# A change to a kernel

A Trainium2 kernel in raw Bass for eight cores. Each change is traced through the code before it is run; then its result is given, and at the end why.

## The inputs

From the reference program:

~~~python
kernel_name = 'mk_seq_postln_d1_jaxref_1024_6e1247'
def setup_inputs(seed: int = 0):
    np.random.seed(seed)
    _w = jnp.asarray
    def _L0_attn_setup():
        import jax, jax.numpy as jnp
        import numpy as np
        B, L, D = (4, 2048, 1024)
        S = 4096
        DV = 1024
        key = jax.random.key(seed)
        k1, k2, k3 = jax.random.split(key, 3)
        return {'inputs': jax.random.normal(k1, (B, L, D), dtype=jnp.float32), 'key_param_tokens': jax.random.normal(k2, (S, D), dtype=jnp.float32), 'value_param_tokens': jax.random.normal(k3, (S, DV), dtype=jnp.float32)}
    _L0_attn_in = _L0_attn_setup()
    def _L0_ffn_setup():
        import jax, jax.numpy as jnp
        import numpy as np
        B, S, D_MODEL, D_HIDDEN = (4, 2048, 1024, 4096)
        def act_quant(x):
            scale = 127.0 / jnp.clip(jnp.max(jnp.abs(x), axis=-1, keepdims=True), 1e-05)
            return jnp.clip(jnp.round(x * scale), -128, 127) / scale
        def weight_quant(w):
            scale = 1.0 / jnp.clip(jnp.mean(jnp.abs(w)), 1e-05)
            return jnp.clip(jnp.round(w * scale), -1, 1) / scale
        def bit_linear(x, w):
            xq = x + jax.lax.stop_gradient(act_quant(x) - x)
            wq = w + jax.lax.stop_gradient(weight_quant(w) - w)
            return jnp.einsum('bsd,hd->bsh', xq, wq)
        def depthwise_conv1d(x_bcl, w, b):
            y = jax.lax.conv_general_dilated(x_bcl, w, window_strides=(1,), padding=[(1, 1)], dimension_numbers=('NCH', 'OIH', 'NCH'), feature_group_count=x_bcl.shape[1])
            return y + b[None, :, None]
        key = jax.random.key(seed)
        ks = jax.random.split(key, 5)
        lim1 = 1.0 / np.sqrt(D_MODEL)
        lim2 = 1.0 / np.sqrt(D_HIDDEN)
        limc = 1.0 / np.sqrt(3.0)
        return {'x': jax.random.normal(ks[0], (B, S, D_MODEL), dtype=jnp.float32), 'w1': jax.random.uniform(ks[1], (D_HIDDEN, D_MODEL), jnp.float32, -lim1, lim1), 'conv_w': jax.random.uniform(ks[2], (D_HIDDEN, 1, 3), jnp.float32, -limc, limc), 'conv_b': jax.random.uniform(ks[3], (D_HIDDEN,), jnp.float32, -limc, limc), 'w2': jax.random.uniform(ks[4], (D_MODEL, D_HIDDEN), jnp.float32, -lim2, lim2)}
    _L0_ffn_in = _L0_ffn_setup()
    _d = {
        "L0_attn_inputs": _L0_attn_in["inputs"],
        "L0_attn_key_param_tokens": _L0_attn_in["key_param_tokens"],
        "L0_attn_value_param_tokens": _L0_attn_in["value_param_tokens"],
        "L0_ffn_w1": _L0_ffn_in["w1"],
        "L0_ffn_conv_w": _L0_ffn_in["conv_w"],
        "L0_ffn_conv_b": _L0_ffn_in["conv_b"],
        "L0_ffn_w2": _L0_ffn_in["w2"],
    }
    _x0 = _d["L0_attn_inputs"]
    _d["L0_attn_inputs"] = jax.random.normal(jax.random.fold_in(jax.random.key(seed), 1), (16, 2048, 1024), dtype=_x0.dtype)
    del _x0
    return _d
~~~

## The kernel

This version passes the check below. Parts that the changes do not touch are left out, as marked.

~~~python
import contextlib
import numpy as np
import concourse.bass as bass
import concourse.mybir as mybir
from concourse.ap import AP
from concourse.bass_utils import run_bass_kernel_spmd
F32 = mybir.dt.float32
BF16 = mybir.dt.bfloat16
I32 = mybir.dt.int32
I16 = mybir.dt.int16
I8 = mybir.dt.int8
F8 = mybir.dt.float8e4
# ... lines 13 to 17 left out
def W(*items):
    out = []
    for it in items:
        if it is None:
            continue
        if isinstance(it, tuple) and it and all(
                sub is None or isinstance(sub, tuple) for sub in it):
            for sub in it:
                if sub is not None and sub[1] > 0:
                    out.append(sub)
            continue
        s, v = it
        if v > 0:
            out.append((s, v))
    return tuple(out)
TRUNCATE_AT = None
class Sched:
# ... lines 35 to 43 left out
    def cur(self, sem):
        return (sem, self.cnt.get(sem, 0))
# ... lines 46 to 56 left out
    def barrier(self):
        f = W(*[(s, v) for s, v in self.cnt.items()])
        for e in ENGINES:
            self.streams[e].append((f, None, None, self.seq))
        self.seq += 1
# ... lines 62 to 85 left out
def build_core(D=1024, S=4096, H=4096, L=2048, Bc=2):
    TA = 512
    T = Bc * L
    d8, s32, h32 = D // 128, S // 128, H // 128
    nA = T // TA
    nT = TA // 128
    nW = T // TA
    nWq = L // TA
    sqrtS = float(np.float32(np.sqrt(S)))
    ndh = max(1, D // 512)
    dw = D // ndh
    nbn = max(1, D // 512)
    UW = 512
    NWT = 4
    nKc, nVc = 16, 16
    kc_w = S // nKc
# ... lines 102 to 106 left out
    xT_in = nc.dram_tensor("xT", [nA, 128, d8 * TA], F32, kind="ExternalInput").ap()
    kT_in = nc.dram_tensor("kT", [nKc, 128, d8 * kc_w], F32, kind="ExternalInput").ap()
    v_in = nc.dram_tensor("v", [128, s32 * D], F32, kind="ExternalInput").ap()
    w1T_in = nc.dram_tensor("w1T", [D, H], F32, kind="ExternalInput").ap()
    w2T_in = nc.dram_tensor("w2T", [H, D], F32, kind="ExternalInput").ap()
    cwb_in = nc.dram_tensor("cwb", [H, 4], F32, kind="ExternalInput").ap()
    out_hbm = nc.dram_tensor("out", [T, D], F32, kind="ExternalOutput").ap()
    y_sc = nc.dram_tensor("y_sc", [T, D], F32, kind="Internal").ap()
    yqT_sc = nc.dram_tensor("yqT_sc", [D, T], BF16, kind="Internal").ap()
    w1T_sc = nc.dram_tensor("w1T_sc", [D, H], F8, kind="Internal").ap()
# ... lines 117 to 123 stand in the diff
                 + [f"qs{i}" for i in range(2)] + [f"ql{i}" for i in range(2)]
                 + [f"qo{i}" for i in range(2)])
    sems = {s: outer.enter_context(nc.semaphore(s)) for s in sem_names}
    sc = Sched()
    O = sc.op
    pA = outer.enter_context(nc.psum_tensor("pA", [128, 2048], F32))
    pB = outer.enter_context(nc.psum_tensor("pB", [128, 1536], F32))
    pC = pB[:, 1024:1536]
    pDf = outer.enter_context(nc.psum_tensor("pD", [128, 512], F32))
    pD = pDf.bitcast(BF16)
    identb = sbuf("identb", [128, 128], BF16)
    identf = sbuf("identf", [128, 128], F32)
    ones_c = sbuf("ones_c", [128, 1], F32)
    ones_sq = sbuf("ones_sq", [128, 128], F32)
    ry_all = sbuf("ry_all", [128, T // 128], F32)
    R1 = sbuf("R1", [128, 16384], F32)
    R2 = sbuf("R2", [128, 16384], F32)
    R3 = sbuf("R3", [128, 8192], F32)
    mhalf = sbuf("mhalf", [128, 4], F32)
    cwb_sb = sbuf("cwb_sb", [128, h32 * 4], F32)
    wtot = sbuf("wtot", [128, 2], F32)
    wsc = sbuf("wsc", [128, 2], F32)
    mwv = sbuf("mwv", [128, 2], F32)
    m2s_col = sbuf("m2s_col", [128, 1], F32)
    def ident_init(g, buf):
# ... lines 149 to 182 stand in the diff
            W(last["xT"]), "qxT", 16)
    last = {k: None for k in ("xT", "mm1", "pC", "pD", "acc", "rl2", "y", "yqT", "ry", "mm2")}
    pA_free = [None] * 4
    pB_free = [None] * 2
    sq_free = [None] * 2
# ... lines 188 to 193 stand in the diff
        k_ok.append(O("gpsimd", lambda g, c=c: g.dma_start(
            out=KT[:, d8 * kc_w * c:d8 * kc_w * (c + 1)], in_=kT_in[c]),
            (), f"qk{c}", 16))
    O("gpsimd", lambda g: g.memset(identb[:], 0.0), (), "gp")
    O("gpsimd", lambda g: ident_init(g, identb), W(sc.cur("gp")), "gp")
    O("gpsimd", lambda g: g.memset(identf[:], 0.0), (), "gp")
    O("gpsimd", lambda g: ident_init(g, identf), W(sc.cur("gp")), "gp")
    for buf, val in ((ones_c, 1.0), (ones_sq, 1.0), (mhalf, -0.5)):
        O("gpsimd", lambda g, b=buf, v=val: g.memset(b[:], v), (), "gp")
    consts_ok = sc.cur("gp")
# ... lines 204 to 211 left out
    cwb_ok = sc.cur("qc")
# ... lines 213 to 221 left out
    wst = {"ld": 0, "n": 0, "free": [None] * NWT, "qfree": [None] * 2, "scale_ok": None}
    w_ld = {}
    def issue_wload():
# ... lines 225 to 228 left out
        src, _, r, cc, _ = units[u % nU]
# ... lines 230 to 265 left out
    def tern_unit(u):
        b, qb = u % NWT, u % 2
        _, dst, r, cc, col = units[u - nU]
# ... lines 269 to 279 left out
    means = list(range(nU))
    terns = list(range(nU, 2 * nU))
    def wstep(n, on_act=False):
        for _ in range(n):
            if means:
                mean_unit(means.pop(0), on_act)
                if not means:
                    mean_finalize()
            elif terns:
                tern_unit(terns.pop(0))
    def emit_yq(n, q_ok):
        b = n % 2
        for j in range(d8):
            O("tensor", lambda t, j=j, b=b: t.transpose(
                pD[:, 128 * j:128 * (j + 1)],
                yqb[b][:, 128 * j:128 * (j + 1)], identb[:]),
                W(q_ok, last["pD"], consts_ok) if j == 0 else (),
                "pe" if j == d8 - 1 else None)
        yqb_free[b] = sc.cur("pe")
        O("vector", lambda v, b=b: v.tensor_copy(yqT_sb[:], pD[:]),
          W(sc.cur("pe"), yqTs_free[0]), "ve")
        last["pD"] = sc.cur("ve")
        yqTs_free[0] = O("gpsimd", lambda s, n=n, b=b: s.dma_start(
# ... lines 303 to 309 stand in the diff
    for _ in range(NWT):
        issue_wload()
    def kcol(ss, j):
        return d8 * kc_w * (128 * ss // kc_w) + kc_w * j + (128 * ss) % kc_w
    pend_yq = []
    later = []
    def ln1(n, tt, zb, ps, banks, mm_ok, rl2_ok):
        t = {}
        def evac():
# ... lines 319 to 329 left out
        def aggr():
# ... lines 331 to 333 left out
            t["mv"] = sc.cur("ve")
            t["rstd"] = O("gpsimd", lambda g: g.tensor_tensor(
                rstd[:], ve1[:], mhalf[:, 0:1], ALU.pow),
                W(sc.cur("ve"), consts_ok), "gp")
        def norm():
            O("vector", lambda v: v.tensor_scalar(
                z[zb][:], z[zb][:], mv[:, 0:1], rstd[:], ALU.subtract, ALU.mult),
                W(t["rstd"], t["z"], t["mv"]), "ve")
            t["y"] = sc.cur("ve")
# ... lines 343 to 348 stand in the diff
        def scales():
            O("vector", lambda v: v.tensor_scalar(am[:, 0:1], am[:, 0:1], 1e-5, None, ALU.max),
              W(sc.cur("ve")), "ve")
            am_ok = sc.cur("ve")
            O("vector", lambda v: v.reciprocal(am[:, 1:2], am[:, 0:1]), W(am_ok), "ve")
            O("vector", lambda v: v.tensor_scalar(
                ry_all[:, n:n + 1], am[:, 0:1], 1.0 / 127.0, None, ALU.mult),
                W(am_ok), "ve")
            O("vector", lambda v: v.tensor_scalar(am[:, 1:2], am[:, 1:2], 127.0, None, ALU.mult),
# ... lines 358 to 374 left out
    def row_norms():
        for c in range(nT):
            O("tensor", lambda t, c=c: t.matmul(
                pC[:, c:c + 1], acc[:, 128 * c:128 * (c + 1)], ones_c[:],
                start=True, stop=True),
                W(acc_ok, last["pC"], consts_ok) if c == 0 else (),
                "pe" if c == nT - 1 else None)
        last["acc"] = sc.cur("pe")
        O("vector", lambda v: v.tensor_scalar(
            rl2a[:], pC[:, 0:nT], 1.0 / S, None, ALU.mult),
            W(sc.cur("pe"), last["rl2"]), "ve")
        last["pC"] = sc.cur("ve")
        last["rl2"] = O("gpsimd", lambda g: g.tensor_tensor(
# ... lines 388 to 644 stand in the diff
        hb, cb2 = c % 3, c % 3
        O("scalar", lambda s: s.activation(
            ca[cb2][:], htr[hb][:, 0:TA], AF.Identity,
            scale=cwb_sb[:, 4 * c:4 * c + 1], bias=cwb_sb[:, 4 * c + 3:4 * c + 4]),
            W(D1_tok[c], cwb_ok, ca_free[cb2]), "ac")
        a1 = sc.cur("ac")
        if all_vector(c):
            return a1, a1
        O("scalar", lambda s: s.activation(
# ... lines 654 to 662 left out
    def add_taps(c, a1, a2):
        hb, cb2 = c % 3, c % 3
# ... lines 665 to 676 left out
        htr_free[hb] = (d2, a2)
# ... lines 678 to 684 left out
    silu_tok = {}
    def silu(w, c0, nc_):
        edge = hc[:].rearrange("p (c t e) -> p c t e", e=2, t=TA)[
            :, c0 // 2:(c0 + nc_) // 2, 0:TA:TA - 1, :]
        eng, sem = ("vector", "ve") if all_vector(c0 + nc_ - 1) else ("gpsimd", "gp")
        e_ok = O(eng, lambda g: g.tensor_tensor(
            edge, corr_w[:, w, c0 // 2:(c0 + nc_) // 2, :, :], edge, ALU.add),
            W(add_tok[c0 + nc_ - 2], add_tok[c0 + nc_ - 1], hl_ok[c0 + nc_ - 1]), sem)
        silu_tok[c0 + nc_] = O("scalar", lambda s: s.activation(
            hc[:, TA * c0:TA * (c0 + nc_)], hc[:, TA * c0:TA * (c0 + nc_)], AF.Silu),
            W(e_ok), "ac")
    def part_max(c0, nc_, t0, t1, dst):
# ... lines 697 to 703 stand in the diff
    def finals_b(w, red_ok):
# ... lines 705 to 716 stand in the diff
        O("vector", lambda v: v.reciprocal(s24[:], am4[:]), W(am_ok), "ve")
# ... lines 718 to 730 stand in the diff
        hw = TA // 2
        o = hw * half
        src = hcp[:, NG // 2 * g:NG // 2 * (g + 1), :, o:o + hw]
        dst = hq[:].rearrange("p (c t) -> p c t", c=h32)[:, NG * g:NG * (g + 1), o:o + hw]
        O("vector", lambda v, k=k, src=src, o=o: v.tensor_tensor(
            qi[k][:].rearrange("p (c e t) -> p c e t", c=NG // 2, e=2), src,
            pDf[:, o:o + hw].unsqueeze(1).unsqueeze(1).to_broadcast([128, NG // 2, 2, hw]),
            ALU.mult),
            W(s2_ok[w], qi_free[k]), "ve")
        d5 = sc.cur("ve")
# ... lines 741 to 747 stand in the diff
        hq_ok[(w, half, g)] = qi_free[k]
    due = []
    def mm4(w, tt, k):
        pr = tt % 2
        half = tt // 2
        for h in range(ndh):
            O("tensor", lambda t, k=k, h=h, tt=tt, pr=pr: t.matmul(
                pA[:, 1024 * pr + 512 * h:1024 * pr + 512 * (h + 1)],
# ... lines 756 to 763 stand in the diff
                fr[f"hq{half}"] = sc.cur("pe")
            due.extend(ln2(w, tt, sc.cur("pe")))
    def ln2(w, tt, mm_ok):
        n = nT * w + tt
        pr, yb = tt % 2, n % 2
        t = {}
        def evac():
# ... lines 771 to 777 stand in the diff
                O("vector", lambda v, bb=bb: v.bn_stats(
                    bst[:, 6 * bb:6 * (bb + 1)], yw[yb][:, 512 * bb:512 * (bb + 1)]),
                    W(ev), "ve")
        def aggr():
            O("vector", lambda v: v.bn_aggr(mvb[:], bst[:]), W(sc.cur("ve")), "ve")
            t["mv"] = sc.cur("ve")
            O("vector", lambda v: v.tensor_scalar(veb[:], mvb[:, 1:2], 1e-5, None, ALU.add),
              W(t["mv"]), "ve")
            t["rs"] = O("gpsimd", lambda g: g.tensor_tensor(
                rsb[:], veb[:], mhalf[:, 0:1], ALU.pow), W(sc.cur("ve"), fr["rsb"]), "gp")
        def norm():
# ... lines 789 to 796 left out
                out=out_hbm[128 * n:128 * (n + 1), :], in_=yw[yb][:]), W(o_ok), f"qo{yb}", 16)
            if n + 2 < nW * nT:
                load_y(n + 2)
        return [evac, stats, aggr, norm]
    def step_due(n=1):
        for _ in range(n):
            if due:
                due.pop(0)()
    def take(mm, n):
# ... lines 806 to 811 stand in the diff
        if w + 1 == nW:
            take(mm, 8)
            for g in halves:
                quant(w, 1, g)
                take(mm, 8)
                step_due()
            while mm:
                take(mm, 8)
                step_due()
# ... lines 821 to 831 stand in the diff
            m3(w1, c)
            if len(prev) == 2:
                add_taps(*prev.pop(0))
# ... lines 835 to 853 stand in the diff
        add_taps(*prev.pop(0))
        silu(w1, 30, 2)
        if w1 + 1 < nW:
            load_window(w1 + 1)
        step_due()
        part_max(24, 4, 0, TA, pm)
        join_max()
        take(mm, 20)
# ... lines 862 to 868 left out
        d_ok = finals_b(w1, max_ok)
# ... lines 870 to 892 left out
def kernel(L0_attn_inputs, L0_attn_key_param_tokens, L0_attn_value_param_tokens,
# ... lines 894 to 897 left out
    w1 = np.asarray(L0_ffn_w1, dtype=np.float32)
    w2 = np.asarray(L0_ffn_w2, dtype=np.float32)
    S, D = k.shape
# ... lines 901 to 908 left out
    B, L, D = x.shape
# ... lines 910 to 925 left out
~~~

## The check

Each version is built for the chip and then run in the instruction-level simulator with its race detector on. The run must end, and the outputs must be finite and agree with the reference within bounds. A version can fail by a data race, a semaphore race, a deadlock, NaN or inf, wrong values, a read of memory that it has not written, or a refusal by the build. The simulator fills memory that was never written with NaN and refuses most reads of bytes that still belong to an earlier tile.

## Change 1, to the kernel above

~~~diff
--- before.py
+++ after.py
@@ -117,7 +117,7 @@
     w2T_sc = nc.dram_tensor("w2T_sc", [H, D], F8, kind="Internal").ap()
     outer = contextlib.ExitStack()
     sbuf = lambda name, shape, dt=F32: outer.enter_context(nc.sbuf_tensor(name, shape, dt))
-    sem_names = (["pe", "ve", "ac", "gp", "qc", "qxT", "qw1", "qw2", "qt", "qh"]
+    sem_names = (["pe", "ve", "ac", "gp", "qc", "qxT", "qw1", "qw1b", "qw2", "qt", "qh"]
                  + [f"qk{i}" for i in range(nKc)] + [f"qv{i}" for i in range(nVc)]
                  + [f"qx{i}" for i in range(3)] + [f"qy{i}" for i in range(3)]
                  + [f"qq{i}" for i in range(2)] + [f"qg{i}" for i in range(NWT)]
@@ -149,34 +149,61 @@
         return g.affine_select(out=buf[:], in_=buf[:], compare_op=ALU.not_equal,
                                fill=1.0, base=0, pattern=[[-1, 128]],
                                channel_multiplier=1)
-    pa = contextlib.ExitStack()
-    asb = lambda name, shape, dt=F32: pa.enter_context(nc.sbuf_tensor(name, shape, dt))
     KT = R1.bitcast(BF16)
     W8 = R1.bitcast(F8)
     W1T = W8[:, 0:d8 * H]
     W2T = W8[:, d8 * H:d8 * H + h32 * D]
     V_sb = R2.bitcast(BF16)
     g_sb = R3.bitcast(BF16)
-    xT_sb = asb("xT_sb", [128, d8 * TA], BF16)
-    z = [asb(f"z{i}", [128, D], F32) for i in range(3)]
-    qtmp = asb("qtmp", [128, D // 2], F32)
-    yqb = [asb(f"yqb{i}", [128, D], BF16) for i in range(2)]
-    yqT_sb = asb("yqT_sb", [128, D], BF16)
-    sq = [asb(f"sq{i}", [128, TA], F32) for i in range(2)]
-    acc = asb("acc", [128, TA], F32)
-    wtmp = [asb(f"wtmp{i}", [128, UW], F32) for i in range(NWT)]
-    wqi = asb("wqi", [128, UW], I16)
-    wqb = [asb(f"wqb{i}", [128, UW], F8) for i in range(2)]
     nU1 = (d8 * H) // UW
     nU2 = (h32 * D) // UW
-    wsum = asb("wsum", [128, nU1 + nU2], F32)
-    rl2 = asb("rl2", [128, nT], F32)
-    rl2a = asb("rl2a", [128, nT], F32)
-    bnst = asb("bnst", [128, nbn * 6], F32)
-    mv = asb("mv", [128, 2], F32)
-    ve1 = asb("ve1", [128, 1], F32)
-    rstd = asb("rstd", [128, 1], F32)
-    am = asb("am", [128, 2], F32)
+    nH = 2 * (nW - 1)
+    xT_sb = sbuf("xT_sb", [128, d8 * TA], BF16)
+    X = sbuf("X", [128, 4224], F32)
+    Z = sbuf("Z", [128, 5120], F32)
+    Xh, X8 = X.bitcast(I16), X.bitcast(F8)
+    Zb, Z8 = Z.bitcast(BF16), Z.bitcast(I8)
+    sq = [X[:, TA * i:TA * (i + 1)] for i in range(2)]
+    acc = X[:, 1024:1536]
+    wtmp = [X[:, 1536 + UW * i:1536 + UW * (i + 1)] for i in range(NWT)]
+    wqi = Xh[:, 2 * 3584:2 * 3584 + UW]
+    wqb = [X8[:, 4 * 3840 + UW * i:4 * 3840 + UW * (i + 1)] for i in range(2)]
+    wsum = X[:, 4096:4096 + nU1 + nU2]
+    z = [Z[:, D * i:D * (i + 1)] for i in range(3)]
+    qtmp = Z[:, 3072:3584]
+    yqb = [Zb[:, 2 * 3584 + D * i:2 * 3584 + D * (i + 1)] for i in range(2)]
+    yqT_sb = Zb[:, 2 * 4608:2 * 4608 + D]
+    yqTw = xT_sb
+    htr = [X[:, (TA + 2) * i:(TA + 2) * (i + 1)] for i in range(3)]
+    ca = [X[:, 1544 + TA * i:1544 + TA * (i + 1)] for i in range(3)]
+    corr = X[:, 3080:3080 + nW * h32 * 2]
+    S_sb = [X[:, 3592:3592 + TA], Z[:, 4608:5120]]
+    bord = X[:, 4104:4104 + 8 * nH]
+    yw = [Z[:, D * i:D * (i + 1)] for i in range(2)]
+    qi = [Z8[:, 4 * 2048 + 2048 * i:4 * 2048 + 2048 * (i + 1)] for i in range(2)]
+    runmax = Z[:, 3072:3584]
+    pm = Z[:, 3584:4096]
+    ct = Z[:, 4096:4608]
+    diag = pm
+    yqh = sbuf("yqh", [128, d8 * nH], BF16)
+    Sh = sbuf("Sh", [128, nH], F32)
+    shd = sbuf("shd", [128, nH], F32)
+    ryw = sbuf("ryw", [128, T // 128], F32)
+    am4 = sbuf("am4", [128, nT], F32)
+    s24 = sbuf("s24", [128, nT], F32)
+    rh2 = [sbuf(f"rh2{i}", [128, nT], F32) for i in range(2)]
+    bst = sbuf("bst", [128, 12], F32)
+    mvb = sbuf("mvb", [128, 2], F32)
+    veb = sbuf("veb", [128, 1], F32)
+    rsb = sbuf("rsb", [128, 1], F32)
+    nmr = sbuf("nmr", [128, 1], F32)
+    rl2 = sbuf("rl2", [128, nT], F32)
+    rl2a = sbuf("rl2a", [128, nT], F32)
+    bnst = sbuf("bnst", [128, nbn * 6], F32)
+    mv = sbuf("mv", [128, 2], F32)
+    ve1 = sbuf("ve1", [128, 1], F32)
+    rstd = sbuf("rstd", [128, 1], F32)
+    am = sbuf("am", [128, 2], F32)
     def load_xT(i):
         return O("gpsimd", lambda g, i=i: g.dma_start(
             out=xT_sb[:], in_=xT_in[i]),
@@ -188,6 +215,7 @@
     z_free = [None] * 3
     yqb_free = [None] * 2
     yqTs_free = [None]
+    y_st, yqT_st = {}, {}
     xT_ok = load_xT(0)
     k_ok, v_ok = [], []
     for c in range(nKc):
@@ -303,7 +331,7 @@
             out=yqT_sc.rearrange("(j p) t -> p j t", p=128)[:, :, 128 * n:128 * (n + 1)],
             in_=yqT_sb[:].rearrange("p (j t) -> p j t", j=d8)),
             W(sc.cur("ve")), "qq0", 16)
-        last["yqT"] = None
+        yqT_st[n] = yqTs_free[0]
     for n in range(3):
         load_x(n)
     wst["free"] = [v_ok[-1]] * NWT
@@ -343,6 +371,7 @@
             t["st"] = O("gpsimd", lambda s: s.dma_start(
                 out=y_sc[128 * n:128 * (n + 1), :], in_=z[zb][:]),
                 W(t["y"]), f"qy{zb}", 16)
+            y_st[n] = t["st"]
         def maxabs():
             O("vector", lambda v: v.reduce_max(
                 am[:, 0:1], z[zb][:], axis=AX.X, apply_absolute_value=True), W(t["y"]), "ve")
@@ -388,257 +417,162 @@
             rl2[:], rl2a[:], mhalf[:, 0:nT], ALU.pow),
             W(sc.cur("ve"), consts_ok), "gp")
         return last["rl2"]
-    def mm2(dst, tt, h, k, free):
+    def mm2(dst, tt, h, k, free, sig=False):
         O("tensor", lambda t: t.matmul(
             dst, g_sb[:, k * TA + 128 * tt:k * TA + 128 * (tt + 1)],
             V_sb[:, k * D + dw * h:k * D + dw * (h + 1)],
             start=(k == 0), stop=(k == s32 - 1)),
             W(g_ok[k], v_ok[k // vc_n], free if k == 0 else None),
-            "pe" if k == s32 - 1 else None)
-    for i in range(nA):
-        g_ok = []
-        for ss in range(s32):
-            b = ss % 2
-            lo = 512 * b
-            for j in range(d8):
-                O("tensor", lambda t, ss=ss, j=j, lo=lo: t.matmul(
-                    pB[:, lo:lo + TA],
-                    KT[:, kcol(ss, j):kcol(ss, j) + 128],
-                    xT_sb[:, j * TA:(j + 1) * TA],
-                    start=(j == 0), stop=(j == d8 - 1)),
-                    W(xT_ok, k_ok[(128 * ss) // kc_w], pB_free[b]) if j == 0 else (),
-                    "pe" if j == d8 - 1 else None)
-            mm_ok = sc.cur("pe")
-            O("scalar", lambda s, ss=ss, lo=lo: s.activation(
-                g_sb[:, ss * TA:(ss + 1) * TA], pB[:, lo:lo + TA], AF.Gelu),
-                W(mm_ok, last["mm2"] if ss == 0 and i > 0 else None), "ac")
-            pB_free[b] = sc.cur("ac")
-            g_ok.append(sc.cur("ac"))
-            O("scalar", lambda s, ss=ss, b=b: s.activation(
-                sq[b][:], g_sb[:, ss * TA:(ss + 1) * TA], AF.Square),
-                W(sc.cur("ac"), sq_free[b]), "ac")
-            if ss == 0:
-                O("vector", lambda v, b=b: v.tensor_copy(acc[:], sq[b][:]),
-                  W(sc.cur("ac"), last["acc"]), "ve")
-            else:
-                O("vector", lambda v, b=b: v.tensor_tensor(acc[:], acc[:], sq[b][:], ALU.add),
-                  W(sc.cur("ac"), acc_ok), "ve")
-            acc_ok = sc.cur("ve")
-            sq_free[b] = acc_ok
-            if later:
-                later.pop(0)()
-            elif i > 0 and (means or ss % 2 or i == nA - 1):
-                wstep(1)
-            if ss % 8 == 5 and pend_yq:
-                emit_yq(*pend_yq.pop(0))
-        while later:
-            later.pop(0)()
-        last["xT"] = sc.cur("pe")
-        if i + 1 < nA:
-            xT_ok = load_xT(i + 1)
-        if i == 0:
-            places = [(pA[:, 0:512], pA[:, 512:1024]), (pA[:, 1024:1536], pA[:, 1536:2048]),
-                      (pB[:, 0:512], pB[:, 512:1024])]
-            pB_old = (pB_free[0], pB_free[1])
-            m_ok = {}
-            for k in range(s32):
-                for tt in range(3):
-                    for h in range(ndh):
-                        mm2(places[tt][h], tt, h, k, pB_old if tt == 2 else None)
-                    m_ok[tt] = sc.cur("pe")
-                if k == 3:
-                    rl2_ok = row_norms()
-            parts = [ln1(tt, tt, tt, ps, banks, m_ok[tt], rl2_ok) for tt, ps, banks in (
-                (0, pA[:, 0:D], ((pA_free, 0), (pA_free, 1))),
-                (1, pA[:, 1024:1024 + D], ((pA_free, 2), (pA_free, 3))),
-                (2, pB[:, 0:D], ((pB_free, 0), (pB_free, 1))))]
-            for p in parts:
-                p[0]()
-            for step in parts[0][1:]:
-                step()
-            later += parts[1][1:] + parts[2][1:]
-        for tt in range(3 if i == 0 else 0, nT):
-            n = i * nT + tt
-            zb = n % 3
-            b0 = 0 if i == 0 else 2 * (tt % 2)
-            for h in range(ndh):
-                for k in range(s32):
-                    mm2(pA[:, 512 * (b0 + h):512 * (b0 + h) + dw], tt, h, k, pA_free[b0 + h])
-                mm_ok = sc.cur("pe")
-                if h == 0 and len(pend_yq) == 2:
-                    emit_yq(*pend_yq.pop(0))
-                if tt == 0 and h == 0:
-                    rl2_ok = row_norms()
-            steps = ln1(n, tt, zb, pA[:, 512 * b0:512 * b0 + D],
-                        ((pA_free, b0), (pA_free, b0 + 1)), mm_ok, rl2_ok)
-            if tt == nT - 1 and i + 1 < nA:
-                wstep(8, True)
-                later += steps
-                continue
-            for q, step in enumerate(steps):
-                step()
-                if i > 0 and q in (2, 7):
-                    wstep(3 if means else 1 + (q == 2), True)
-        last["mm2"] = sc.cur("pe")
-    wstep(len(terns))
-    while pend_yq:
-        emit_yq(*pend_yq.pop(0))
-    lastmm1 = last["xT"]
-    w1_free = W(lastmm1, wst["qfree"][0], wst["qfree"][1])
-    w1_ok = O("sync", lambda s: s.dma_start(
-        out=W1T[:, 0:d8 * H].rearrange("p (j h) -> p j h", j=d8),
-        in_=w1T_sc.rearrange("(j p) h -> p j h", p=128)), w1_free, "qw1", 16)
-    w2_ok = O("sync", lambda s: s.dma_start(
-        out=W2T[:].rearrange("p (c d) -> p c d", c=h32),
-        in_=w2T_sc.rearrange("(c p) d -> p c d", p=128)), w1_free, "qw2", 16)
-    pa.close()
-    sc.barrier()
+            "pe" if k == s32 - 1 or (sig and k % 2 == 1) else None)
     hc = R2
     hcp = hc[:].rearrange("p (c t e) -> p c e t", c=h32 // 2, e=2)
     hct = hc[:].rearrange("p (c t e) -> p t c e", c=h32 // 2, e=2)
     hq = R3.bitcast(BF16)
-    nH = 2 * (nW - 1)
-    yqTw = sbuf("yqTw", [128, d8 * TA], BF16)
-    yqh = sbuf("yqh", [128, d8 * nH], BF16)
-    corr = sbuf("corr", [128, nW * h32 * 2], F32)
-    Sh = sbuf("Sh", [128, nH], F32)
-    shd = sbuf("shd", [128, nH], F32)
-    ryw = sbuf("ryw", [128, T // 128], F32)
-    S_sb = [sbuf(f"S_sb{i}", [128, TA], F32) for i in range(2)]
-    htr = [sbuf(f"htr{i}", [128, TA + 2], F32) for i in range(3)]
-    ca = [sbuf(f"ca{i}", [128, TA], F32) for i in range(3)]
-    ct = sbuf("ct", [128, TA], F32)
-    runmax = sbuf("runmax", [128, TA], F32)
-    pm = sbuf("pm", [128, TA], F32)
-    diag = pm
-    qi = [sbuf(f"qi{i}", [128, 2048], I8) for i in range(2)]
-    yw = [sbuf(f"yw{i}", [128, D], F32) for i in range(2)]
-    am4 = sbuf("am4", [128, nT], F32)
-    s24 = sbuf("s24", [128, nT], F32)
-    rh2 = [sbuf(f"rh2{i}", [128, nT], F32) for i in range(2)]
-    bst = sbuf("bst", [128, 12], F32)
-    mvb = sbuf("mvb", [128, 2], F32)
-    veb = sbuf("veb", [128, 1], F32)
-    rsb = sbuf("rsb", [128, 1], F32)
-    nmr = sbuf("nmr", [128, 1], F32)
-    fr = {"yqTw": None, "S0": None, "S1": None, "pD": None, "diag": None, "red": None,
+    fr = {"yqTw": None, "S0": None, "S1": None, "diag": None, "red": None,
           "hq0": None, "hq1": None, "nmr": None, "rsb": None, "ct": None}
     ms_free = [None, None, None]
     htr_free = [None] * 3
     ca_free = [None] * 3
     hc_free = [None] * h32
     qi_free = [None] * 2
-    pA_free = [None, None]
     yw_free = [None, None]
     yl = {}
     S_ok, yq_ok, s2_ok, rh2_ok = {}, {}, {}, {}
     hq_ok = {}
     D1_tok, add_tok = {}, {}
+    got = {}
     def load_window(w):
         yq_ok[w] = O("sync", lambda s, w=w: s.dma_start(
             out=yqTw[:].rearrange("p (j t) -> p j t", j=d8),
             in_=yqT_sc.rearrange("(j p) t -> p j t", p=128)[:, :, TA * w:TA * (w + 1)]),
-            W(fr["yqTw"]), "qt", 16)
+            W(fr["yqTw"], yqT_st[nT * w + nT - 1]), "qt", 16)
     def load_y(n):
         yl[n] = O("sync", lambda s, n=n: s.dma_start(
             out=yw[n % 2][:], in_=y_sc[128 * n:128 * (n + 1), :]),
-            W(yw_free[n % 2]), f"ql{n % 2}", 16)
-    def diag_of(src, ready):
+            W(yw_free[n % 2], y_st[n]), f"ql{n % 2}", 16)
+    def load_ffn():
+        fr["yqTw"] = last["xT"]
+        load_window(0)
+        w1v = W1T[:, 0:d8 * H].rearrange("p (j h) -> p j h", j=d8)
+        w1s = w1T_sc.rearrange("(j p) h -> p j h", p=128)
+        w_free = W(last["xT"], wst["qfree"][0], wst["qfree"][1])
+        got["w1"] = [O("sync", lambda s, q=q: s.dma_start(
+            out=w1v[:, :, H // 2 * q:H // 2 * (q + 1)],
+            in_=w1s[:, :, H // 2 * q:H // 2 * (q + 1)]), w_free, ("qw1", "qw1b")[q], 16)
+            for q in range(2)]
+        got["w2"] = O("sync", lambda s: s.dma_start(
+            out=W2T[:].rearrange("p (c d) -> p c d", c=h32),
+            in_=w2T_sc.rearrange("(c p) d -> p c d", p=128)), w_free, "qw2", 16)
+    def diag_of(src, ready, buf):
         O("vector", lambda v: v.tensor_tensor(
-            diag[:].rearrange("p (c t) -> p c t", c=nT),
+            buf[:].rearrange("p (c t) -> p c t", c=nT),
             identf[:].unsqueeze(1).to_broadcast([128, nT, 128]),
             src.unsqueeze(2).to_broadcast([128, nT, 128]), ALU.mult),
-            W(ready, fr["diag"]), "ve")
+            W(ready, fr["diag"], consts_ok), "ve")
         return sc.cur("ve")
-    def rows_to_all(dst_psum, free_tok, ready):
-        fr["diag"] = O("tensor", lambda t: t.matmul(dst_psum, ones_sq[:], diag[:],
+    def rows_to_all(dst_psum, free_tok, ready, buf):
+        fr["diag"] = O("tensor", lambda t: t.matmul(dst_psum, ones_sq[:], buf[:],
                                                     start=True, stop=True),
                        W(ready, free_tok), "pe")
         return fr["diag"]
-    def s_prep_a(w):
-        return diag_of(ryw[:, nT * w:nT * (w + 1)], ryw_ok)
-    def s_prep_b(w, ready):
-        ok = rows_to_all(pDf[:], fr["pD"], ready)
+    def s_prep_a(w, buf):
+        return diag_of(ryw[:, nT * w:nT * (w + 1)], got["ryw"], buf)
+    def s_prep_b(w, ready, buf):
+        ok = rows_to_all(pDf[:], last["pD"], ready, buf)
         S_ok[w] = O("scalar", lambda s: s.activation(S_sb[w % 2][:], pDf[:], AF.Copy),
-                    W(ok, fr[f"S{w % 2}"]), "ac")
-        fr["pD"] = S_ok[w]
-    load_window(0)
-    for n in range(2):
-        load_y(n)
-    for b in range(1, nW):
-        O("sync", lambda s, b=b: s.dma_start(
-            out=yqh[:].rearrange("p (j e) -> p j e", j=d8)[:, :, 2 * b - 2:2 * b],
-            in_=yqT_sc.rearrange("(j p) t -> p j t", p=128)[:, :, TA * b - 1:TA * b + 1]),
-            (), "qh", 16)
-    yqh_ok = sc.cur("qh")
-    O("vector", lambda v: v.tensor_scalar(ryw[:], ry_all[:], mwv[:, 0:1], None, ALU.mult),
-      W(wst["mw_ok"]), "ve")
-    ryw_ok = sc.cur("ve")
-    O("vector", lambda v: v.memset(corr[:], 0.0), (), "ve")
-    for i in range(3):
-        O("vector", lambda v, i=i: v.memset(htr[i][:], 0.0), (), "ve")
-    zero_ok = sc.cur("ve")
-    O("vector", lambda v: v.tensor_scalar(
-        shd[:, 0:nH:2], ryw[:, nT - 1:T // 128 - 1:nT], identf[:, 127:128], None, ALU.mult),
-        W(ryw_ok), "ve")
-    O("vector", lambda v: v.tensor_scalar(
-        shd[:, 1:nH:2], ryw[:, nT:T // 128:nT], identf[:, 0:1], None, ALU.mult),
-        W(ryw_ok), "ve")
-    for b in range(nWq, nW, nWq):
-        O("vector", lambda v, b=b: v.memset(shd[:, 2 * b - 2:2 * b], 0.0),
-          W(sc.cur("ve")), "ve")
-    O("tensor", lambda t: t.matmul(pDf[:, 0:nH], ones_sq[:], shd[:], start=True, stop=True),
-      W(sc.cur("ve")), "pe")
-    O("vector", lambda v: v.tensor_copy(Sh[:], pDf[:, 0:nH]), W(sc.cur("pe")), "ve")
-    sh_ok = sc.cur("ve")
-    fr["pD"] = sh_ok
-    s_prep_b(0, s_prep_a(0))
+                    W(ok, fr[f"S{w % 2}"], yqTs_free[0] if w == 1 else None), "ac")
+        last["pD"] = S_ok[w]
+    def ffn_setup():
+        old = W(last["acc"], wst["qfree"][0], wst["qfree"][1])
+        O("vector", lambda v: v.memset(corr[:], 0.0), old, "ve")
+        for i in range(3):
+            O("vector", lambda v, i=i: v.memset(htr[i][:, 0:TA + 2:TA + 1], 0.0), old, "ve")
+        got["zero"] = sc.cur("ve")
+        scale_rows(0, nT)
+        s_prep_b(0, s_prep_a(0, ca[2]), ca[2])
+    def scale_rows(n0, n1):
+        O("vector", lambda v: v.tensor_scalar(
+            ryw[:, n0:n1], ry_all[:, n0:n1], mwv[:, 0:1], None, ALU.mult),
+            W(wst["mw_ok"], sc.cur("ve")), "ve")
+        got["ryw"] = sc.cur("ve")
+    def borders_setup():
+        for b in range(1, nW):
+            O("sync", lambda s, b=b: s.dma_start(
+                out=yqh[:].rearrange("p (j e) -> p j e", j=d8)[:, :, 2 * b - 2:2 * b],
+                in_=yqT_sc.rearrange("(j p) t -> p j t", p=128)[:, :, TA * b - 1:TA * b + 1]),
+                W(yqT_st[nT * b]), "qh", 16)
+        got["yqh"] = sc.cur("qh")
+        scale_rows(nT, T // 128 - nT + 1)
+        O("vector", lambda v: v.tensor_scalar(
+            shd[:, 0:nH:2], ryw[:, nT - 1:T // 128 - 1:nT], identf[:, 127:128], None,
+            ALU.mult), W(got["ryw"]), "ve")
+        O("vector", lambda v: v.tensor_scalar(
+            shd[:, 1:nH:2], ryw[:, nT:T // 128:nT], identf[:, 0:1], None, ALU.mult),
+            W(got["ryw"]), "ve")
+        for b in range(nWq, nW, nWq):
+            O("vector", lambda v, b=b: v.memset(shd[:, 2 * b - 2:2 * b], 0.0),
+              W(sc.cur("ve")), "ve")
+        O("tensor", lambda t: t.matmul(pDf[:, 0:nH], ones_sq[:], shd[:],
+                                       start=True, stop=True),
+          W(sc.cur("ve"), last["pD"]), "pe")
+        O("vector", lambda v: v.tensor_copy(Sh[:], pDf[:, 0:nH]), W(sc.cur("pe")), "ve")
+        last["pD"] = got["sh"] = sc.cur("ve")
+    def border_mm(o):
+        for c in range(8 * o, 8 * o + 8):
+            for j in range(d8):
+                O("tensor", lambda t, c=c, j=j: t.matmul(
+                    pB[:, 1024 + nH * c:1024 + nH * (c + 1)],
+                    W1T[:, j * H + 128 * c:j * H + 128 * (c + 1)],
+                    yqh[:, j * nH:(j + 1) * nH], start=(j == 0), stop=(j == d8 - 1)),
+                    W(got["yqh"], got["w1"][c // 16], ms_free[2]) if j == 0 else (),
+                    "pe" if j == d8 - 1 else None)
+        got[("hp", o)] = sc.cur("pe")
+    def border_corr(o):
+        hp = pB[:, 1024 + 8 * nH * o:1024 + 8 * nH * (o + 1)].rearrange(
+            "p (c n) -> p c n", c=8)
+        bv = bord[:].rearrange("p (c n) -> p c n", c=8)
+        O("vector", lambda v: v.tensor_tensor(
+            bv, hp, Sh[:].unsqueeze(1).to_broadcast([128, 8, nH]), ALU.mult),
+            W(got[("hp", o)], got["sh"], sc.cur("ve")), "ve")
+        ok = ms_free[2] = sc.cur("ve")
+        cv = corr.rearrange("p (w c e q) -> p e c q w", w=nW, e=2, q=2)
+        tv = cwb_sb[:].rearrange("p (c q k) -> p k c q", q=2, k=4)
+        sv = bord[:].rearrange("p (c q w e) -> p e c q w", q=2, e=2, w=nW - 1)
+        for e, tap, w0 in ((0, 0, 1), (1, 2, 0)):
+            for q in range(2):
+                O("vector", lambda v, e=e, tap=tap, w0=w0, q=q: v.tensor_tensor(
+                    cv[:, e, 4 * o:4 * o + 4, q, w0:w0 + nW - 1], sv[:, e, :, q, :],
+                    tv[:, tap, 4 * o:4 * o + 4, q].unsqueeze(2).to_broadcast(
+                        [128, 4, nW - 1]), ALU.mult),
+                    W(ok, got["zero"], cwb_ok), "ve")
+        for c in range(8 * o, 8 * o + 8):
+            hl_ok[c] = sc.cur("ve")
     hl_ok = [None] * h32
+    win = [0]
     corr_w = corr[:].rearrange("p (w c e q) -> p w c e q", w=nW, e=2, q=2)
     def m3(w, c):
-        b = c % 2
-        lo = 512 * (c % 3)
+        bk = c % (3 if w else 2)
+        lo = 512 * bk
         for j in range(d8):
             O("tensor", lambda t, c=c, j=j, lo=lo: t.matmul(
                 pB[:, lo:lo + TA],
                 W1T[:, j * H + 128 * c:j * H + 128 * (c + 1)],
                 yqTw[:, j * TA:(j + 1) * TA], start=(j == 0), stop=(j == d8 - 1)),
-                W(yq_ok[w], w1_ok, ms_free[c % 3]) if j == 0 else (),
+                W(yq_ok[w], got["w1"][c // 16], ms_free[bk]) if j == 0 else (),
                 "pe" if j == d8 - 1 else None)
         ok = sc.cur("pe")
-        if w == 0:
-            for j in range(d8):
-                O("tensor", lambda t, c=c, j=j: t.matmul(
-                    pA[:, 1024 + 512 * b:1024 + 512 * b + nH],
-                    W1T[:, j * H + 128 * c:j * H + 128 * (c + 1)],
-                    yqh[:, j * nH:(j + 1) * nH], start=(j == 0), stop=(j == d8 - 1)),
-                    W(yqh_ok, hl_ok[c - 2] if c >= 2 else None) if j == 0 else (),
-                    "pe" if j == d8 - 1 else None)
-        hok = sc.cur("pe")
         if c == h32 - 1:
             fr["yqTw"] = ok
         hb = c % 3
         O("vector", lambda v, lo=lo, hb=hb: v.tensor_tensor(
             htr[hb][:, 1:TA + 1], pB[:, lo:lo + TA], S_sb[w % 2][:], ALU.mult),
-            W(ok, S_ok[w], htr_free[hb], zero_ok), "ve")
-        ms_free[c % 3] = sc.cur("ve")
+            W(ok, S_ok[w], htr_free[hb], got["zero"]), "ve")
+        ms_free[bk] = sc.cur("ve")
         D1_tok[c] = sc.cur("ve")
         if c == h32 - 1:
             fr[f"S{w % 2}"] = sc.cur("ve")
-        if w == 0:
-            o = 1024 + 512 * b
-            for e, tap, w0 in ((0, 0, 1), (1, 2, 0)):
-                hl_ok[c] = O("vector", lambda v, c=c, e=e, tap=tap, w0=w0, o=o:
-                             v.scalar_tensor_tensor(
-                                 corr_w[:, w0:w0 + nW - 1, c // 2, e, c % 2],
-                                 pA[:, o + e:o + nH:2],
-                                 cwb_sb[:, 4 * c + tap:4 * c + tap + 1], Sh[:, e:nH:2],
-                                 ALU.mult, ALU.mult),
-                             W(hok, sh_ok, zero_ok, cwb_ok), "ve")
-            if c == h32 - 1:
-                pA_free[1] = sc.cur("ve")
     def tap_mid(c):
-        return c % 3 == 1 and c < h32 - 2
+        return win[0] > 0 and c % 3 == 1 and c < h32 - 2
     def all_vector(c):
         return c == h32 - 1
     def taps(c):
@@ -697,7 +631,7 @@
         O("vector", lambda v: v.tensor_reduce(
             dst[:, t0:t1], hct[:, t0:t1, c0 // 2:(c0 + nc_) // 2, :], axis=AX.XY, op=ALU.max,
             apply_absolute_value=True),
-            W(silu_tok[c0 + nc_], fr["red"], fr["diag"], sc.cur("ve")), "ve")
+            W(silu_tok[c0 + nc_], yqb_free[0], fr["red"], fr["diag"], sc.cur("ve")), "ve")
     def join_max():
         O("vector", lambda v: v.tensor_tensor(runmax[:], pm[:], runmax[:], ALU.max),
           W(sc.cur("ve")), "ve")
@@ -705,12 +639,12 @@
         for c in range(nT):
             O("tensor", lambda t, c=c: t.transpose(
                 pDf[:, 128 * c:128 * (c + 1)], runmax[:, 128 * c:128 * (c + 1)], identf[:]),
-                W(red_ok, fr["pD"]) if c == 0 else (), "pe" if c == nT - 1 else None)
+                W(red_ok, last["pD"]) if c == 0 else (), "pe" if c == nT - 1 else None)
         fr["red"] = sc.cur("pe")
         O("vector", lambda v: v.reduce_max(
             am4[:], pDf[:].rearrange("p (c t) -> p c t", c=nT), axis=AX.X),
             W(sc.cur("pe")), "ve")
-        fr["pD"] = sc.cur("ve")
+        last["pD"] = sc.cur("ve")
         O("vector", lambda v: v.tensor_scalar(am4[:], am4[:], 1e-5, None, ALU.max),
           W(sc.cur("ve")), "ve")
         am_ok = sc.cur("ve")
@@ -718,13 +652,13 @@
         O("vector", lambda v: v.tensor_scalar(s24[:], s24[:], 127.0, None, ALU.mult),
           W(sc.cur("ve")), "ve")
         s24_ok = sc.cur("ve")
-        d_ok = diag_of(s24[:], s24_ok)
+        d_ok = diag_of(s24[:], s24_ok, diag)
         O("vector", lambda v, w=w: v.tensor_scalar(
             rh2[w % 2][:], am4[:], m2s_col[:], None, ALU.mult), W(am_ok), "ve")
         rh2_ok[w] = sc.cur("ve")
         return d_ok
     def finals_c(w, ready):
-        s2_ok[w] = rows_to_all(pDf[:], fr["pD"], ready)
+        s2_ok[w] = rows_to_all(pDf[:], last["pD"], ready, diag)
     NG = 8
     def quant(w, half, g):
         k = (half * (h32 // NG) + g) % 2
@@ -741,7 +675,7 @@
         if half == 1:
             for c in range(NG * g, NG * (g + 1)):
                 hc_free[c] = d5
-            fr["pD"] = d5
+            last["pD"] = d5
         qi_free[k] = O("scalar", lambda s, k=k, dst=dst: s.activation(
             dst, qi[k][:].rearrange("p (c t) -> p c t", c=NG), AF.Copy),
             W(d5, fr[f"hq{half}"]), "ac")
@@ -756,8 +690,8 @@
                 hq[:, TA * k + 128 * tt:TA * k + 128 * (tt + 1)],
                 W2T[:, D * k + dw * h:D * k + dw * (h + 1)],
                 start=(k == 0), stop=(k == h32 - 1)),
-                W(hq_ok[(w, half, k // NG)], w2_ok,
-                  pA_free[pr] if k == 0 else None) if h == 0 else (),
+                W(hq_ok[(w, half, k // NG)], got["w2"],
+                  pA_free[2 * pr] if k == 0 else None) if h == 0 else (),
                 "pe" if k == h32 - 1 and h == ndh - 1 else None)
         if k == h32 - 1:
             if tt % 2 == 1:
@@ -771,7 +705,7 @@
             O("vector", lambda v: v.scalar_tensor_tensor(
                 yw[yb][:], pA[:, 1024 * pr:1024 * pr + D], rh2[w % 2][:, tt:tt + 1], yw[yb][:],
                 ALU.mult, ALU.add), W(mm_ok, rh2_ok[w], yl.pop(n)), "ve")
-            pA_free[pr] = sc.cur("ve")
+            pA_free[2 * pr] = sc.cur("ve")
         def stats():
             ev = sc.cur("ve")
             for bb in range(2):
@@ -806,6 +740,119 @@
         for _ in range(n):
             if mm:
                 mm4(*mm.pop(0))
+    for i in range(nA):
+        g_ok = []
+        for ss in range(s32):
+            b = ss % 2
+            lo = 512 * b
+            for j in range(d8):
+                O("tensor", lambda t, ss=ss, j=j, lo=lo: t.matmul(
+                    pB[:, lo:lo + TA],
+                    KT[:, kcol(ss, j):kcol(ss, j) + 128],
+                    xT_sb[:, j * TA:(j + 1) * TA],
+                    start=(j == 0), stop=(j == d8 - 1)),
+                    W(xT_ok, k_ok[(128 * ss) // kc_w], pB_free[b]) if j == 0 else (),
+                    "pe" if j == d8 - 1 else None)
+            mm_ok = sc.cur("pe")
+            O("scalar", lambda s, ss=ss, lo=lo: s.activation(
+                g_sb[:, ss * TA:(ss + 1) * TA], pB[:, lo:lo + TA], AF.Gelu),
+                W(mm_ok, last["mm2"] if ss == 0 and i > 0 else None), "ac")
+            pB_free[b] = sc.cur("ac")
+            g_ok.append(sc.cur("ac"))
+            O("scalar", lambda s, ss=ss, b=b: s.activation(
+                sq[b][:], g_sb[:, ss * TA:(ss + 1) * TA], AF.Square),
+                W(sc.cur("ac"), sq_free[b]), "ac")
+            if ss == 0:
+                O("vector", lambda v, b=b: v.tensor_copy(acc[:], sq[b][:]),
+                  W(sc.cur("ac"), last["acc"]), "ve")
+            else:
+                O("vector", lambda v, b=b: v.tensor_tensor(acc[:], acc[:], sq[b][:], ALU.add),
+                  W(sc.cur("ac"), acc_ok), "ve")
+            acc_ok = sc.cur("ve")
+            sq_free[b] = acc_ok
+            if later:
+                later.pop(0)()
+            elif i > 0 and (means or ss % 2 or ss % 8 == 0 or i == nA - 1):
+                wstep(1)
+            if ss % 8 == 5 and pend_yq:
+                emit_yq(*pend_yq.pop(0))
+        while later:
+            later.pop(0)()
+        last["xT"] = sc.cur("pe")
+        if i + 1 < nA:
+            xT_ok = load_xT(i + 1)
+        if i == 0:
+            places = [(pA[:, 0:512], pA[:, 512:1024]), (pA[:, 1024:1536], pA[:, 1536:2048]),
+                      (pB[:, 0:512], pB[:, 512:1024])]
+            pB_old = (pB_free[0], pB_free[1])
+            m_ok = {}
+            for k in range(s32):
+                for tt in range(3):
+                    for h in range(ndh):
+                        mm2(places[tt][h], tt, h, k, pB_old if tt == 2 else None)
+                    m_ok[tt] = sc.cur("pe")
+                if k == 3:
+                    rl2_ok = row_norms()
+            parts = [ln1(tt, tt, tt, ps, banks, m_ok[tt], rl2_ok) for tt, ps, banks in (
+                (0, pA[:, 0:D], ((pA_free, 0), (pA_free, 1))),
+                (1, pA[:, 1024:1024 + D], ((pA_free, 2), (pA_free, 3))),
+                (2, pB[:, 0:D], ((pB_free, 0), (pB_free, 1))))]
+            for p in parts:
+                p[0]()
+            for step in parts[0][1:]:
+                step()
+            later += parts[1][1:] + parts[2][1:]
+        if i == nA - 1:
+            wstep(len(terns))
+            load_ffn()
+        for tt in range(3 if i == 0 else 0, nT if i + 1 < nA else 2):
+            n = i * nT + tt
+            zb = n % 3
+            b0 = 0 if i == 0 else 2 * (tt % 2)
+            for h in range(ndh):
+                for k in range(s32):
+                    mm2(pA[:, 512 * (b0 + h):512 * (b0 + h) + dw], tt, h, k, pA_free[b0 + h])
+                mm_ok = sc.cur("pe")
+                if h == 0 and len(pend_yq) == 2:
+                    emit_yq(*pend_yq.pop(0))
+                if tt == 0 and h == 0:
+                    rl2_ok = row_norms()
+                    if i == nA - 1:
+                        ffn_setup()
+            steps = ln1(n, tt, zb, pA[:, 512 * b0:512 * b0 + D],
+                        ((pA_free, b0), (pA_free, b0 + 1)), mm_ok, rl2_ok)
+            if tt == nT - 1 and i + 1 < nA:
+                wstep(8, True)
+                later += steps
+                continue
+            for q, step in enumerate(steps):
+                step()
+                if i > 0 and q in (2, 7):
+                    wstep(3 if means else 1 + (q == 2), True)
+            if i == nA - 1:
+                while pend_yq:
+                    emit_yq(*pend_yq.pop(0))
+        last["mm2"] = sc.cur("pe")
+    tiles = {}
+    def values(k):
+        for tt in (2, 3):
+            for h in range(ndh):
+                b0 = 2 * (tt % 2)
+                mm2(pA[:, 512 * (b0 + h):512 * (b0 + h) + dw], tt, h, k, pA_free[b0 + h],
+                    tt == 3 and h == 1)
+            tiles[tt] = sc.cur("pe")
+        if k == s32 - 1:
+            hc_free[k - 1] = hc_free[k] = fr["hq0"] = fr["hq1"] = sc.cur("pe")
+            for tt in (2, 3):
+                b0 = 2 * (tt % 2)
+                n = (nA - 1) * nT + tt
+                due.extend(ln1(n, tt, n % 3, pA[:, 512 * b0:512 * b0 + D],
+                               ((pA_free, b0), (pA_free, b0 + 1)), tiles[tt], rl2_ok))
+                due.append(lambda: emit_yq(*pend_yq.pop(0)))
+        elif k % 2 == 1:
+            hc_free[k - 1] = hc_free[k] = sc.cur("pe")
+    ms_free[0], ms_free[1], ms_free[2] = pB_free[0], pB_free[1], last["pC"]
+    borders_setup()
     for w in range(-1, nW):
         mm = [(w, tt, k) for tt in range(nT) for k in range(h32)] if w >= 0 else []
         halves = [0, 1, 2, 3] if w >= 0 else []
@@ -821,11 +868,16 @@
             step_due(len(due))
             break
         w1 = w + 1
+        win[0] = w1
+        first = w1 == 0
         prev = []
         if halves:
             quant(w, 1, halves.pop(0))
         for c in range(h32):
-            if c < 4:
+            if first and c < 16:
+                values(2 * c)
+                values(2 * c + 1)
+            elif c < 4:
                 take(mm, 8)
             elif c >= 6 and c % 8 != 7:
                 take(mm, 1)
@@ -835,19 +887,33 @@
             prev.append((c,) + taps(c))
             if c >= 6 and c % 4 == 2:
                 silu(w1, c - 6, 4)
-            if c in (12, 20, 27):
-                part_max(c // 8 * 8 - 8, 8, 0, TA // 2, runmax if c == 12 else pm)
-            if c in (13, 21, 28):
-                part_max(c // 8 * 8 - 8, 8, TA // 2, TA, runmax if c == 13 else pm)
-                if c > 13:
-                    join_max()
+            if first and c in (2, 5, 8, 11):
+                border_mm((c - 2) // 3)
+            if first and c in (3, 6, 9, 12):
+                border_corr((c - 3) // 3)
+            for q, at in enumerate((25, 27, 29) if first else (12, 20, 27)):
+                if c == at:
+                    part_max(8 * q, 8, 0, TA // 2, pm if q else runmax)
+                if c == at + 1:
+                    part_max(8 * q, 8, TA // 2, TA, pm if q else runmax)
+                    if q:
+                        join_max()
+            if first and c == 25:
+                scale_rows(T // 128 - nT + 1, T // 128)
+                yw_free[0], yw_free[1] = z_free[0], z_free[1]
+                qi_free[0] = qi_free[1] = z_free[2]
+                fr["ct"] = yqb_free[1]
+                for n in range(2):
+                    load_y(n)
             if c % 2 == 1 and halves:
                 quant(w, 1, halves.pop(0))
-            if c == 7 and w1 + 1 < nW:
-                s_ready = s_prep_a(w1 + 1)
-            if c == 10 and w1 + 1 < nW:
-                s_prep_b(w1 + 1, s_ready)
-            if 2 <= c < 28:
+            if c == (26 if first else 7) and w1 + 1 < nW:
+                s_ready = s_prep_a(w1 + 1, diag)
+            if c == (27 if first else 10) and w1 + 1 < nW:
+                s_prep_b(w1 + 1, s_ready, diag)
+            if first and c >= 16:
+                step_due(2)
+            elif 2 <= c < 28:
                 step_due()
         silu(w1, 28, 2)
         add_taps(*prev.pop(0))
~~~

### Trace

1. The diff, in order.
 - Semaphore `qw1b` is added.
 - The `pa` pool and `pa.close()` go. Its tensors become slices of X (4224 fp32) and Z (5120 fp32), shared with the FFN buffers, and `yqTw = xT_sb`.
 - `y_st` and `yqT_st` record store tokens.
 - `mm2` gains `sig`.
 - The attention loop moves down, and the w1/w2 loads become `load_ffn`. The barrier at the phase change goes, and with it every cross-engine order it gave.
 - `diag_of`, `rows_to_all`, `s_prep_a` and `s_prep_b` take a buffer.
 - `borders_setup`, `border_mm` and `border_corr` use pC and `bord`.
 - `fr["pD"]` becomes `last["pD"]`, and `part_max` gains `yqb_free[0]`.
 - `values(k)` interleaves the last two attention tiles with window 0.
 - Window 0 moves `part_max` to c = 25..30 and the scale preparation to c = 26 and 27.

2. Space. R1, R2 and R3 take 163840 B, X 16896, Z 20480, `xT_sb` 8192: 209408. The older small tensors, rounded to 32 B, add 2112, and the new list adds 1056: 212576. The Trainium skill's SBUF page gives about 208 KiB usable, 212992 B. The printed tensors fit by a few hundred bytes.

3. Slices of X. `wtmp` is 1536..3584, `wqi` 3584..3840, `wqb` 3840..4096, `wsum` 4096..4224. Over them lie `htr` 0..1542, `ca` 1544..3080, `corr` 3080..3592, `S_sb[0]` 3592..4104 and `bord` 4104..4216. Could `corr` be zeroed while a ternary unit still reads? `old = W(last["acc"], wst["qfree"][0], wst["qfree"][1])` waits for the last two stores of quantized weights and for the PE read of `acc`. `scale_rows` waits for `sc.cur("ve")`, and `diag_of`, the matmul and the `S_sb[0]` write follow from it. Closed.

4. R1 and R2 reuse. `w_free` carries `last["xT"]`, the last scores matmul, so the KT reads end before W1T lands. Index `c // 16` picks the half: 16 * 128 = 2048 = H/2. V chunk k is 1024 bf16 = 512 fp32, the same bytes as hc chunk k. At c = 0, `values(0)` and `values(1)` run and k = 1 signals on tt == 3, h == 1, after both tiles' reads, giving `hc_free[0..1]`. At c = 15, k = 31 frees the last pair and `hq0`/`hq1`. `add_taps` runs two chunks behind. Closed.

5. Borders. nH = 14, so pC holds 448 columns. Each group closes before the next `start`. `border_mm(1)` at c = 5 waits for `ms_free[2]`, set by `border_corr(0)` at c = 3. With q = 2, e = 2, w = 7, the 112 columns of `bord` give four pairs. Tap 0 goes to windows 1..7 and tap 2 to 0..6. `silu(0, 0, 4)` at c = 6 needs `hl_ok[3]`, set at c = 3. The yqh load for b = 7 waits for `yqT_st[28]`, already emitted. `scale_rows(4, 29)` covers index 28. Closed.

6. Z reuse. `pm` is `yqb[0]`, `ct` is `yqb[1]`, `runmax` is `qtmp`, and `S_sb[1]` is `yqT_sb`. `due` receives tiles 30 and 31 at c = 15. One step runs at c = 15 and two at each c from 16, 19 before the block at c = 25. The step list of `ln1` is left out. The use of q == 7 shows at least eight steps, and eight each plus two emits makes 18, which would fit. `S_sb[1]` waits for `yqTs_free[0]`.

7. Does the shared `pm`/`diag` keep its order in window 0? `diag = pm`, so both are Z[:, 3584:4096]. Inside one trip the code order is: the `part_max` block, then `s_prep_a`, then `s_prep_b`. With `first` true:
 - c = 25: `part_max(0, 8, 0, 256, runmax)`, which waits for `yqb_free[0]`.
 - c = 26: `part_max(0, 8, 256, 512, runmax)`. Then `s_prep_a(1, diag)` has VectorE write all 512 columns of `pm` with the diagonal matrices of window 1's row scales.
 - c = 27: at = 27 with q = 1 matches, so `part_max(8, 8, 0, 256, pm if q else runmax)` has VectorE write `pm[:, 0:256]`. After it in the same trip, `s_prep_b(1, s_ready, diag)` has TensorE run `t.matmul(dst_psum, ones_sq[:], buf[:]` with `buf = pm`.
 The consumer of the diagonals is thus emitted after another writer of the same bytes.

8. Could a wait order the two accesses? The `part_max` at c = 27 waits for `silu_tok[16]`, `yqb_free[0]`, `fr["red"]`, `fr["diag"]` and `sc.cur("ve")`. Here `fr["diag"]` is still the matmul of `s_prep_b(0, ...)`, which read `ca[2]`. The new matmul's token comes into being only after `part_max` is emitted, so neither this wait nor any earlier VectorE wait can name it. In the other direction, the matmul waits for `ready`, the ve value of `s_prep_a` at c = 26, and for `last["pD"]`, set by work emitted before `part_max`. Neither reaches the ve value of `part_max`. The TensorE read and the VectorE write are unordered both ways. The Trainium skill's overview says the engines run in parallel and synchronize only through semaphores.

9. Does a later window share this? For w1 >= 1, `s_prep_a` is at c = 7, `s_prep_b` at c = 10, and the first `pm` write at c = 20, by when `fr["diag"]` names the right matmul. The trouble is in window 0 alone, from the times 25/27/29 against 26/27. If the write lands first, `S_sb[1]` sums maxima into window 1's scales. If the read lands first the values are right, yet nothing orders the pair.

10. Weighing. The printed aliases of X, R1, R2 and pC are closed by tokens. The `pm` overlap at c = 27 has no edge on any schedule. Wrong values depend on timing, and the race detector should meet the unordered TensorE read and VectorE write first. The forecast is a data race in SBUF.

Verdict before the run: it fails with a data race (chance of passing: 5 in 100).

### Result

The version failed with a data race.

~~~text
RaceCondition: Single-core race (core 0)
WRITE(Z) without proper synchronization with prior op READ(Z) which is PE instruction #4868, but this WRITE is only synchronized with PE instructions through #4867.
Prior Instruction I-15104 :  PE Matmult out=[dt.float32@pD_set:[[512, 128], [1, 512]]] in=[dt.float32@Z_set+3584:[[5120, 128], [1, 512]], dt.float32@ones_sq_set:[[128, 128], [1, 128]]] start_tensor_calc=True stop_tensor_calc=True tile_size=(128, 128) tile_position=(0, 0)  update:S[pe]++1
Current Instruction I-5049 : DVE TensorReduce out=[dt.float32@Z_set+3584:[[5120, 128], [1, 256]]] in=[dt.float32@R2_set+4096:[[16384, 128], [2, 256], [1024, 4], [1, 2]]] op=AluOpType.max axis=AxisListType.XY apply_absolute_value=True  update:S[ve]++1
~~~

## Trying a fix

Steps 7 and 8 found this. READ(Z), PE #4868 on Z+3584 with `ones_sq`, is the matmul of `s_prep_b(1, ...)`. The WRITE(Z), 256 columns from R2+4096, is `part_max(8, 8, 0, 256, pm)` at c = 27, ordered only through PE #4867.

~~~diff
--- before.py
+++ after.py
@@ -910,5 +910,5 @@
             if c == (26 if first else 7) and w1 + 1 < nW:
                 s_ready = s_prep_a(w1 + 1, diag)
-            if c == (27 if first else 10) and w1 + 1 < nW:
+            if c == (26 if first else 10) and w1 + 1 < nW:
                 s_prep_b(w1 + 1, s_ready, diag)
             if first and c >= 16:
~~~

At c = 26 `part_max` writes only `runmax`; `s_prep_a`, then `s_prep_b`, follow in that trip. At c = 27 `fr["diag"]` names the new matmul, so the write of `pm` waits. By c = 26, 21 due steps have been emitted, against a likely 18, so `last["pD"]` and `yqTs_free[0]` should be final. No space or semaphore is added. The main risk is a hidden fault in the left-out lines or after c = 27. Chance of passing: 85 in 100.

The patched version passed the check.

The run confirms that the reordered window 0 passes; the patched version was not run on a chip. The patch cures the fault: the reduction at c = 27 now waits for the matmul that reads `pm`. It gives up the one-trip gap between `s_prep_a` and `s_prep_b`. The "likely 18" due steps rest on left-out lines of `ln1`, and the pass does not give their number.

## Why change 1 failed

The deciding rule is in the code: a wait names only a token that exists when it is emitted. Before the change `s_prep_b` stood at c = 10 and the first `part_max` into `pm` at c = 20, so `fr["diag"]` covered the matmul.

A chip would be exposed too: the Trainium skill's overview says engines synchronize only through semaphores. If the reduction lands first, maxima enter `S_sb[1]` (not run).

The trace in hindsight. The forecast of a data race was right, and steps 7 and 8 decided it. Step 1 is too wide where it says that the tensors of the `pa` pool become slices of X and Z: `xT_sb`, `rl2`, `rl2a`, `bnst`, `mv`, `ve1`, `rstd` and `am` remain tensors of their own, as the count in step 2 has them. It is also wrong that `borders_setup` uses pC and `bord`: it fills `yqh`, `shd` and `Sh` and uses `pDf`, while `border_mm` writes pC and `border_corr` reads pC and writes `bord`. Neither slip touches the race. Step 4 is false where it calls V chunk k "the same bytes as hc chunk k". `hcp` reads `(c t e)` with e = 2, so chunks 2m and 2m+1 interleave over 1024 fp32 columns and only the pair matches V chunks 2m and 2m+1. The closing survives, since `hc_free[k - 1] = hc_free[k]` frees pairs. Step 6 rests on left-out lines of `ln1`: "at least eight steps" is a lower bound, so 18 of 19 is conditional. The failing run does not settle that doubt; the patched version's pass shows no fault there in the simulator.

To carry over. When a change moves a scratch buffer's producer and consumer to new loop trips, list every writer of its aliases in emission order and check that no other writer is emitted between them, since its wait cannot name a consumer token that does not exist yet.
